# A change to a kernel

A Trainium2 kernel in raw Bass. Each change is traced through the code before it is run; then its result is given, and at the end why.

## The inputs

From the reference program:

~~~python
kernel_name = 'mk_hybrid_d1_jaxref_r8_99d317'
~~~

The reference program's inputs, by name, type and shape:

~~~text
L0_attn_a_x: float32 [16, 512, 128]
L0_attn_a_qkv_w: float32 [128, 384]
L0_attn_a_qkv_b: float32 [384]
L0_attn_a_out_w: float32 [128, 128]
L0_attn_a_out_b: float32 [128]
L0_attn_b_W_in: float32 [512, 128]
L0_attn_b_W_x: float32 [40, 256]
L0_attn_b_W_dt: float32 [256, 8]
L0_attn_b_b_dt: float32 [256]
L0_attn_b_A_log: float32 [256, 16]
L0_attn_b_W_bc: float32 [32, 256]
L0_attn_b_W_zy: float32 [256, 256]
L0_attn_b_W_mix: float32 [256, 256]
L0_attn_b_D: float32 [256]
L0_attn_b_ln_gamma: float32 [256]
L0_attn_b_ln_beta: float32 [256]
L0_attn_b_W_out: float32 [128, 256]
L0_ffn_router_w: float32 [8, 128]
L0_ffn_gate_w: float32 [8, 128, 256]
L0_ffn_gate_b: float32 [8, 256]
L0_ffn_up_w: float32 [8, 128, 256]
L0_ffn_up_b: float32 [8, 256]
L0_ffn_down_w: float32 [8, 256, 128]
L0_ffn_down_b: float32 [8, 128]
~~~

## The kernel

This version passes the check below. Parts that the changes do not touch are left out, as marked.

~~~python
from contextlib import ExitStack
import numpy as np
import concourse.bass as bass
from concourse import mybir
P = 128
F32 = mybir.dt.float32
BF16 = mybir.dt.bfloat16
U32 = mybir.dt.uint32
ALU = mybir.AluOpType
ACT = mybir.ActivationFunctionType
AX = mybir.AxisListType.X
B, T, DM = 16, 512, 128
TB = T // P
NH, HD = 16, 8
HG = 4
SCALE = HD ** -0.5
# ... lines 17 to 24 left out
DI, NS, DR = 256, 16, 8
DB = DI // P
# ... lines 27 to 50 stand in the diff
class Signal:
    def __init__(self, sem, before, turn, behind, unit=1):
        self.sem, self.n, self.unit = sem, (before, turn, behind), unit
        self.seen = [0, 0, 0]
        self.total = before + ITERS * turn + behind
    def up(self, at):
        self.seen[at.section] += 1
        return self.unit
    def count(self, at, k):
        before, turn, _ = self.n
        skipped = (0, before, before + ITERS * turn)[at.section]
        value = at.seq * (self.total * self.unit) + (skipped + k) * self.unit
        return value + at.turn * (turn * self.unit) if at.section == 1 else value
    def last(self, at):
        return self.count(at, self.seen[at.section])
def hybrid_kernel(nc, t, out):
    with ExitStack() as ctx:
        sems = []
        def sb(name, shape, dt=F32):
            return ctx.enter_context(nc.sbuf_tensor(name, shape, dt))
        def signal(name, before=0, turn=0, behind=0, unit=1):
            s = Signal(ctx.enter_context(nc.semaphore(name)), before, turn, behind, unit)
            sems.append((name, s))
            return s
        ps = ctx.enter_context(nc.psum_tensor("ps", [P, 8, 512], F32))
# ... lines 76 to 88 left out
        ident = w["ident"]
# ... lines 90 to 92 left out
        held = sb("held", [P, 32])
        gamma_s = sb("gamma_s", [P, DB])
# ... lines 95 to 103 stand in the diff
        stats = sb("stats", [P, TB, 6])
        meanvar = sb("meanvar", [P, TB, 2])
# ... lines 106 to 108 left out
        da = sb("da", [P, 2, NG, TH])
        region = da[:].rearrange("p f g t -> p (f g t)")
        used = [0]
        def piece(n):
            at, used[0] = used[0], used[0] + n
            assert used[0] <= NG * T
            return region[:, at:at + n]
        work = sb("work", [P, (NHID + PROD) * T])
# ... lines 117 to 124 stand in the diff
            return work[:, at * T:(at + n) * T].rearrange("p (k t) -> p k t", t=T)
        slots = piece(2 * TB * NH * QR // 2).bitcast(BF16).rearrange(
# ... lines 127 to 150 left out
        hid = ring(2, 4).rearrange("p (e f) t -> p e f t", f=FB)
        acc = work[:, 6 * T:7 * T].rearrange("p (b c) -> p b c", b=TB)
# ... lines 153 to 172 stand in the diff
        vn = yscT[:].rearrange("p h t -> p (h t)").rearrange("p (b d) -> p b d", b=HB)
        ytmp = sb("ytmp", [P, DB, TH])
# ... lines 175 to 179 left out
        prepared_v = ctx.enter_context(nc.semaphore("prepared_v"))
        x_loaded = signal("x_loaded", 1, unit=16)
        x_free = signal("x_free", 1)
# ... lines 183 to 189 stand in the diff
                self.std = signal(name + "_std", *n)
                self.xn = signal(name + "_xn", *(TB * k for k in n))
# ... lines 192 to 241 left out
        x_mixed_a = signal("x_mixed_a", 1)
        dl_abs = signal("dl_abs", 1)
        dl_relu = signal("dl_relu", 1)
        dl_exp = signal("dl_exp", 1)
        dl_ln = signal("dl_ln", 1)
# ... lines 247 to 253 stand in the diff
        bc_done = signal("bc_done", *front)
        ss_done = signal("ss_done", *front)
        nrm_done = signal("nrm_done", *front)
# ... lines 257 to 271 stand in the diff
        zvar = signal("zvar", *back)
        zstd = signal("zstd", *back)
        znmr = signal("znmr", *back)
        v_done = signal("v_done", *back)
        vt_done = signal("vt_done", *back)
        ytmp_done = signal("ytmp_done", 0, 2, 0)
# ... lines 278 to 282 left out
        bank = lambda n: ps[:, n, :]
# ... lines 284 to 287 left out
        half5 = ps[:, 5, :].rearrange("p (b c) -> p b c", b=HB)
        half6 = ps[:, 6, :].rearrange("p (b c) -> p b c", b=HB)
        n_loads = len(WEIGHTS) + 2
        block = ctx.enter_context(nc.Block())
        def begin_with(start, steps):
            seen = [list(s.seen) for _, s in sems]
            for step in range(steps):
                start(Place(0, 0), step)
            for (_, s), before in zip(sems, seen):
                s.seen[:] = before
        @block.sync
        def _(eng):
# ... lines 300 to 305 left out
            eng.dma_start(w_dt[DR:DR + 1, :], t["b_dt"]).then_inc(loaded, 16)
# ... lines 307 to 317 stand in the diff
            eng.dma_start(out_t[B - 1], x_out).then_inc(stored.sem, 16)
            eng.wait_ge(stored.sem, 16 * (B + 1))
# ... lines 320 to 323 left out
        def _(eng):
# ... lines 325 to 475 left out
            def ssm_inputs(at):
# ... lines 477 to 509 left out
                for cb in range(NCB):
                    if cb >= 4:
                        eng.wait_ge(da_ready.sem, da_ready.count(at, cb - 3))
# ... lines 513 to 521 left out
                eng.wait_ge(da_ready.sem, da_ready.count(at, NCB))
            def tokens(hf, tb, shift=1):
                at = (hf * HB + tb) * P + shift
                return slice(at, at + P)
            def front_x(at, hf, kf):
                if at.section or kf:
                    eng.wait_ge(c_copied.sem, c_copied.count(at, kf))
# ... lines 529 to 534 left out
            def front_y(at, hf, kf):
                eng.wait_ge(y_ready.sem, y_ready.count(at, kf + 1 if at.section else 1))
# ... lines 537 to 542 left out
                for tb in range(HB):
                    for h in range(DB):
                        mm = eng.matmul(half6[:, tb, :], yT[:, h, tokens(hf, tb)], mix_y[:, h, :],
                                        start=False, stop=(tb == HB - 1 and h == DB - 1))
# ... lines 547 to 571 stand in the diff
                    for h in range(DB):
                        mm = eng.matmul(half5[:, tb, h * P:(h + 1) * P],
                                        yscT[:, h, tb * P:(tb + 1) * P], ident[:], start=False,
                                        stop=(tb == HB - 1 and h == DB - 1))
                mm.then_inc(z_done.sem, z_done.up(at))
            def back_v(at, hf, kb):
                eng.wait_ge(v_done.sem, v_done.count(at, kb + 1))
                for h in range(DB):
                    for tb in range(HB):
                        mm = eng.transpose(ps[:, 5, h * TH + tb * P:h * TH + (tb + 1) * P],
                                           vn[:, tb, h * P:(h + 1) * P], ident[:])
# ... lines 583 to 636 stand in the diff
                            eng.wait_ge(y_ready.sem, y_ready.count(at, 1))
                            for e in range(DB):
                                gate_y(0, e)
                        back_d(at, hf)
# ... lines 641 to 647 stand in the diff
                    mm = eng.matmul(ps[:, 6 + e, hf * TH:(hf + 1) * TH],
                                    w["w_zy"][:, h, e * P:(e + 1) * P],
                                    yT[:, h, hf * TH:(hf + 1) * TH],
# ... lines 651 to 656 left out
            def ssm_output(at):
                eng.wait_ge(y_ready.sem, y_ready.count(at, 2))
# ... lines 659 to 671 left out
            with eng.Fori(0, B) as b:
                at = Place(b, 0)
# ... lines 674 to 686 stand in the diff
                mixture(at, Place(b + 1, 0))
        @block.scalar
        def _(eng):
# ... lines 690 to 693 left out
            def copy_turned(at, n, dst, src):
                eng.wait_ge(n.turned.sem, n.turned.count(at, 1))
                eng.activation(dst, src, ACT.Copy).then_inc(n.xnT.sem, n.xnT.up(at))
            def start(at, step):
# ... lines 698 to 701 left out
                if step >= 2:
# ... lines 703 to 705 left out
                    eng.activation(qk_slots[:, 0, :, s + 1:s + 3, :],
                                   qk_slots[:, 0, :, s:s + 1, :].broadcast_to([P, TB * NH, 2, HD]),
                                   ACT.Copy).then_inc(repeated_a.sem, repeated_a.up(at))
            def attention(at):
# ... lines 710 to 717 left out
                def copy_max(h):
                    eng.wait_ge(max_turned.sem, max_turned.count(at, h + 1))
                    eng.activation(heads[BIAS:BIAS + 2, h % QUAD, 0], ps[BIAS:BIAS + 2, 6, :],
                                   ACT.Copy).then_inc(max_copied.sem, max_copied.up(at))
                def exp(h, kb):
# ... lines 723 to 725 left out
                    eng.activation(probsT[:, h % HG, kb, :], bank(3 + (TB * h + kb) % 2), ACT.Exp,
                                   scale=SCALE).then_inc(exped.sem, exped.up(at))
# ... lines 728 to 745 left out
            def mixture(at, coming=None):
# ... lines 747 to 750 left out
                def silu(u):
# ... lines 752 to 755 left out
                    eng.activation(gs[:, u % 2, :], bank(u % 2), ACT.Silu,
                                                 bias=w["gate_b"][:, e, f:f + 1]
# ... lines 758 to 770 left out
            def ssm_inputs(at):
# ... lines 772 to 784 left out
                eng.activation(sp[1], sp[1], ACT.Exp, scale=-1.0).then_inc(dl_exp.sem, dl_exp.up(at))
                eng.wait_ge(dl_exp.sem, dl_exp.count(at, 1))
                eng.activation(sp[3], sp[1], ACT.Ln, bias=one[:]).then_inc(dl_ln.sem, dl_ln.up(at))
                eng.wait_ge(xmix_done.sem, xmix_done.count(at, 1))
                eng.activation(x_bc[:].rearrange("p b c -> p (b c)"), ps[:, 7, 0:P], ACT.Copy)
                eng.activation(x_mixed[:].rearrange("p b c -> p (b c)"),
                               ps[:, 0:2, :].rearrange("p k c -> p (k c)"), ACT.Copy
                               ).then_inc(x_mixed_a.sem, x_mixed_a.up(at))
# ... lines 793 to 804 stand in the diff
            def front_root(at, hf, kf):
                eng.wait_ge(ss_done.sem, ss_done.count(at, kf + 1))
                eng.activation(nrm[:], ss[:], ACT.Sqrt).then_inc(nrm_done.sem, nrm_done.up(at))
            def front_c(at, hf, kf):
                eng.wait_ge(c_rep.sem, c_rep.count(at, kf + 1))
# ... lines 810 to 851 stand in the diff
                    eng.activation(gz[:, e, :], bank(6 + e), ACT.Silu
                                   ).then_inc(z2_silu.sem, z2_silu.up(at))
            eng.wait_ge(loaded, 16 * n_loads)
            eng.activation(decay[:], w["a_log"][:], ACT.Exp).then_inc(prep_a, 1)
            eng.wait_ge(prepared, 1)
            begin_with(start, 2 + PARTS)
            with eng.Fori(0, B) as b:
                at = Place(b, 0)
# ... lines 860 to 874 stand in the diff
        def _(eng):
# ... lines 876 to 879 left out
            def moments(at, src, done, nb=TB, vchain=vchain):
                for tb in range(nb):
                    ins = eng.bn_stats(stats[:, tb, :], src[:, tb, :])
                ins.then_inc(vchain.sem, vchain.up(at))
                eng.wait_ge(vchain.sem, vchain.last(at))
                hold(eng)
                for tb in range(nb):
                    ins = eng.bn_aggr(meanvar[:, tb, :], stats[:, tb, :])
                ins.then_inc(done.sem, done.up(at))
# ... lines 889 to 891 left out
            def scale(at, n, src, chain):
                eng.wait_ge(n.std.sem, n.std.count(at, 1))
                eng.reciprocal(rstd[:], std[:]).then_inc(chain.sem, chain.up(at))
                eng.wait_ge(chain.sem, chain.last(at))
# ... lines 896 to 899 left out
            def start(at, step):
# ... lines 901 to 921 left out
                if step == 5:
# ... lines 923 to 930 left out
                    for half, (first, second, op) in enumerate(((even, odd, ALU.subtract), (odd, even, ALU.add))):
# ... lines 932 to 935 left out
                        ins = eng.tensor_tensor(r[:, half], ta, tc, op)
# ... lines 937 to 957 left out
                if step == 8:
                    for part, (low, high) in enumerate(K_SLOTS):
                        if part == PARTS - 1:
                            eng.wait_ge(part_done.sem, part_done.count(at, PARTS))
                        ins = eng.tensor_copy(
# ... lines 963 to 1013 left out
            def mixture(at, dst, ready, coming=None):
# ... lines 1015 to 1031 left out
                for tb in range(TB):
                    ins = eng.max(top[:, tb, :], rt[:, 2, tb, :])
# ... lines 1034 to 1036 left out
                for tb in range(TB):
                    ins = eng.max_index(topi[:, tb, :], top[:, tb, :], rt[:, 2, tb, :])
# ... lines 1039 to 1073 left out
                def add_expert(e):
                    eng.wait_ge(downed.sem, downed.count(at, e + 1))
                    to = dst if e == NE - 1 else acc
                    for tb in range(TB):
                        ins = eng.scalar_tensor_tensor(
# ... lines 1079 to 1104 left out
            def ssm_inputs(at):
                norm(at, n_ssm, x_res)
                eng.memset(yT[:], 0.0).then_inc(y_ready.sem, y_ready.up(at))
# ... lines 1108 to 1112 left out
                flat = delta[:].rearrange("p b c -> p (b c)")
                eng.tensor_scalar(flat, sp[1], -0.5, 1.0, ALU.mult, ALU.add
                                  ).then_inc(vchain.sem, vchain.up(at))
                eng.wait_ge(vchain.sem, vchain.last(at))
# ... lines 1117 to 1119 left out
                eng.wait_ge(vchain.sem, vchain.last(at))
                eng.tensor_tensor(sp[2], sp[2], flat, ALU.mult).then_inc(vchain.sem, vchain.up(at))
                eng.wait_ge(vchain.sem, vchain.last(at))
                eng.tensor_tensor(sp[2], sp[0], sp[2], ALU.subtract).then_inc(vchain.sem, vchain.up(at))
                eng.wait_ge(vchain.sem, vchain.last(at))
                eng.wait_ge(dl_ln.sem, dl_ln.count(at, 1))
                eng.tensor_tensor(flat, sp[2], sp[3], ALU.add).then_inc(dl_ready.sem, dl_ready.up(at))
                eng.wait_ge(dl_ready.sem, dl_ready.count(at, 1))
                front_bc(at, 0, 0)
# ... lines 1129 to 1161 stand in the diff
            def front_norm(at, hf, kf):
                eng.wait_ge(nrm_done.sem, nrm_done.count(at, kf + 1))
                eng.tensor_scalar(rn[:], nrm[:], EPS, None, ALU.max).then_inc(vchain.sem, vchain.up(at))
                eng.wait_ge(vchain.sem, vchain.last(at))
# ... lines 1166 to 1178 stand in the diff
            def back_norm(at, hf, kb):
                eng.wait_ge(zstd.sem, zstd.count(at, kb + 1))
                eng.reciprocal(rstd[:, 0:HB], std[:, 0:HB]).then_inc(vchain.sem, vchain.up(at))
                eng.wait_ge(vchain.sem, vchain.last(at))
                eng.scalar_tensor_tensor(
                    out=nmr[:, 0:HB], in0=meanvar[:, 0:HB, 0], scalar=-1.0, in1=rstd[:, 0:HB],
                    op0=ALU.mult, op1=ALU.mult).then_inc(znmr.sem, znmr.up(at))
            def back_y(at, hf, kb):
                eng.wait_ge(vt_done.sem, vt_done.count(at, kb + 1))
                eng.wait_ge(ytmp_done.sem, ytmp_done.count(at, kb + 1))
                for h in range(DB):
                    ins = eng.scalar_tensor_tensor(
                        out=yT[:, h, hf * TH + 1:(hf + 1) * TH + 1], in0=ps[:, 5, h * TH:(h + 1) * TH],
                        scalar=gamma_s[:, h:h + 1], in1=ytmp[:, h, :], op0=ALU.mult, op1=ALU.add)
                ins.then_inc(y_ready.sem, y_ready.up(at))
            def scan_unit(at, hf, ks, kb, kf):
                other = 1 - hf
                follows = kb is not None
                for p in range(NP):
# ... lines 1198 to 1207 stand in the diff
                        if p == DVE_NORM:
                            back_norm(at, other, kb)
# ... lines 1210 to 1220 stand in the diff
                    eng.wait_ge(z2_silu.sem, z2_silu.count(at, e + 1))
                    eng.tensor_tensor(gy[:, e, :], gz[:, e, :], yT[:, e, 1:T + 1], ALU.mult
# ... lines 1223 to 1231 left out
            eng.tensor_scalar(gamma_s[:], w["gamma"][:], STEP, None, ALU.mult)
            eng.tensor_scalar(beta_s[:], w["beta"][:], STEP, None, ALU.mult)
# ... lines 1234 to 1236 left out
            ins = eng.tensor_scalar(mix_y[:], w["w_mix"][:], -1.0, None, ALU.mult)
            ins.then_inc(prepared_v, 1)
            eng.wait_ge(prepared_v, 1)
# ... lines 1240 to 1249 stand in the diff
            with eng.Fori(0, B) as b:
                at = Place(b, 0)
# ... lines 1252 to 1258 left out
                with eng.Fori(0, ITERS) as i:
                    turn = Place(b, 1, i)
# ... lines 1261 to 1269 left out
        def _(eng):
            def scan_unit(at, hf, ks, ready, follows):
                if not follows:
                    eng.wait_ge(stored.sem, stored.count(at, 1))
# ... lines 1274 to 1293 stand in the diff
                scan_unit(at, 0, 0, 1, False)
                with eng.Fori(0, ITERS) as i:
                    turn = Place(b, 1, i)
# ... lines 1297 to 1303 left out
def kernel(**inputs):
# ... lines 1305 to 1313 left out
    sel = np.tile(np.eye(GC, dtype=np.float32), (NK, 1))
    arrays = {
        "x": a["L0_attn_a_x"],
        "ident": np.eye(P, dtype=np.float32), "sel": sel,
        "cosine": _rows(cosine), "sine": _rows(sine),
        "experts": wide(np.arange(NE, dtype=np.float32)),
# ... lines 1320 to 1326 stand in the diff
        "router": f("router_w").T,
# ... lines 1328 to 1343 left out
~~~

## The check

Each version is built for the chip and then run in the instruction-level simulator with its race detector on. The run must end, and the outputs must be finite and agree with the reference within bounds. A version can fail by a data race, a semaphore race, a deadlock, NaN or inf, wrong values, a read of memory that it has not written, or a refusal by the build. The simulator fills memory that was never written with NaN and refuses most reads of bytes that still belong to an earlier tile.

## Change 1, to the kernel above

~~~diff
--- before.py
+++ after.py
@@ -27,24 +27,26 @@
 GC = 32
 NK = P // GC
 NCB = DI // GC
-NMP = NS // (2 * NK)
-NP = NMP * NCB
-NG = 2 * NP
+NM = NS // NK
+NG = NM * NCB
+NP = NG // 2
+QP = NP // NM
 PROD = 8
 ITERS, STEP, EPS = 8, 0.99, 1e-5
 TH = T // 2
 HB = TH // P
 RING = (0, 1, 2, 4)
 NHID = 4
-PE_X, PE_Z, PE_V, PE_Y, PE_C, PE_D = 3, 5, 8, 10, 13, 14
+PE_X, PE_Z, PE_V, PE_Y, PE_C, PE_D = 7, 5, 8, 10, 14, 12
 DVE_VAR, DVE_NORM, DVE_Y, DVE_BC, DVE_BCN, DVE_DU = 3, 4, 6, 7, 8, 8
 FIRST_C = 4
 AHEAD = 2
 MAX_AT = 3
 PE_START, ACT_START = (1, 2, 3), (4, 7)
 DVE_START = ((1,), (2,), (3,), (4, 5), (6,), (7,), (8,), (9,))
-BATCH = NP // 4
-LAG = 2
+BATCH = 2
+NB = NP // BATCH
+LAG = 3
 class Place:
     def __init__(self, seq, section, turn=0):
         self.seq, self.section, self.turn = seq, section, turn
@@ -95,9 +97,7 @@
         beta_s = sb("beta_s", [P, DB])
         decay = sb("decay", [P, NG])
         mix_y = sb("mix_y", [P, DB, DI])
-        first_da = sb("first_da", [P, NG])
-        carry = sb("carry", [P, NG])
-        mix_yd = sb("mix_yd", [P, DB, DI])
+        hend = sb("hend", [P, NG])
         x_in = sb("x_in", [P, TB, DM])
         x_res = sb("x_res", [P, TB, DM])
         xnT = sb("xnT", [P, T])
@@ -117,8 +117,8 @@
         gate_w = sb("gate_w", [P, NE, DF])
         up_w = sb("up_w", [P, NE, DF])
         down_w = sb("down_w", [P, NE, FB, DM])
-        diag = sb("diag", [P, 2, HB, NS, P])
-        third = diag[:].rearrange("p f b n t -> p (f b n t)")
+        scan_in = sb("scan_in", [P, NM, HB, NCB, NK, GC])
+        third = scan_in[:].rearrange("p m b e k c -> p (m b e k c)")
         scr = third[:, 2048:6144]
         x_out = work[:, 8 * T:9 * T].rearrange("p (b c) -> p b c", b=TB)
         def ring(at, n):
@@ -153,20 +153,19 @@
         xT = ring(0, DB)
         yT = sb("yT", [P, DB, T + 1])
         x_mixed = sb("x_mixed", [P, TB, DI])
-        x_skip = sb("x_skip", [P, TB, DI])
+        skip_u = sb("skip_u", [P, 2, HB, DI])
         x_bc = sb("x_bc", [P, TB, 2 * NS])
         dtlow = sb("dtlow", [DR + 1, T])
         cT = dtlow[0:NE]
         delta = sb("delta", [P, TB, DI])
         sp = [scr[:, 1024 * k:1024 * (k + 1)] for k in range(4)]
-        bcs = sb("bcs", [P, HB, 2, NS])
         bcq = sb("bcq", [P, HB, 2, NS])
-        bcn = sb("bcn", [P, HB, 2, NS])
+        bcn = sb("bcn", [P, 2, HB, 2, NS])
         ss = sb("ss", [P, HB * 2])
         nrm = sb("nrm", [P, HB * 2])
         rn = sb("rn", [P, HB * 2])
         du = sb("du", [P, 2, HB, DI])
-        crep = sb("crep", [P, 2, NMP, T])
+        crep = sb("crep", [P, 2, NM, TH])
         hst = work[:, 0:NHID * T].rearrange("p (k t) -> p k t", t=T)
         prod = work[:, NHID * T:].rearrange("p (k t) -> p k t", t=T)
         yscT = sb("yscT", [P, DB, TH])
@@ -183,7 +182,7 @@
         experts_loaded = ctx.enter_context(nc.semaphore("experts_loaded"))
         out_ready = signal("out_ready", behind=1)
         stored = signal("stored", behind=1, unit=16)
-        vchain = signal("vchain", 51, 12, 20)
+        vchain = signal("vchain", 50, 12, 20)
         class Norm:
             def __init__(self, name, *n):
                 self.var = signal(name + "_var", *n)
@@ -247,7 +246,6 @@
         dl_ready = signal("dl_ready", 1)
         dl_rep = signal("dl_rep", NCB)
         da_ready = signal("da_ready", NCB)
-        da_saved = signal("da_saved", 1)
         da_cut = signal("da_cut", 1)
         y_ready = signal("y_ready", 1, 2, 2)
         front = (2, 2, 0)
@@ -257,15 +255,16 @@
         bc_normed = signal("bc_normed", *front)
         u_done = signal("u_done", *front)
         du_done = signal("du_done", *front)
+        skip_done = signal("skip_done", *front)
         c_rep = signal("c_rep", *front)
         c_copied = signal("c_copied", *front)
-        filled = signal("filled", *(NMP * n for n in front))
+        filled = signal("filled", NM + 1, 2 * NM, NM - 1)
         scan = (1, 2, 1)
         b_done = signal("b_done", *(NP * n for n in scan))
         scanned = signal("scanned", *(NP * n for n in scan))
-        carried = signal("carried", NP, NP)
+        ended = [signal(f"ended{k}", NP // NHID, NP // NHID, unit=16) for k in range(NHID)]
         prod_done = signal("prod_done", *(NP * n for n in scan))
-        nsummed = signal("nsummed", 4 - LAG, 2 * 4, 4 + LAG)
+        nsummed = signal("nsummed", NB - LAG, 2 * NB, NB + LAG)
         back = (0, 2, 2)
         ysc_copied = signal("ysc_copied", *back)
         z_done = signal("z_done", *back)
@@ -307,11 +306,28 @@
             eng.dma_start(down_b[:], t["down_b"]).then_inc(stored.sem, 16)
             for dst, name in ((gate_w, "gate_w"), (up_w, "up_w"), (down_w, "down_w")):
                 eng.dma_start(dst[:], t[name]).then_inc(experts_loaded, 16)
+            def keep_ends(at, ks):
+                for p in range(NP):
+                    eng.wait_ge(scanned.sem, scanned.count(at, NP * ks + p + 1))
+                    eng.dma_start(
+                        hend[:, 2 * p:2 * p + 2],
+                        hst[:, p % NHID, :].rearrange("p (s t) -> p s t", s=2)[:, :, TH - 1],
+                        allow_slow_non_contiguous=True).then_inc(ended[p % NHID].sem, ended[p % NHID].up(at))
+            def loop_ends(b):
+                keep_ends(Place(b, 0), 0)
+                with eng.Fori(0, ITERS) as i:
+                    keep_ends(Place(b, 1, i), 1)
             with eng.Fori(0, B - 1) as b:
+                loop_ends(b)
                 eng.wait_ge(x_free.sem, b + 1)
                 eng.dma_start(x_in[:], x_t[b + 1]).then_inc(x_loaded.sem, 16)
                 eng.wait_ge(out_ready.sem, b + 1)
                 eng.dma_start(out_t[b], x_out).then_inc(stored.sem, 16)
+            begun = [list(e.seen) for e in ended]
+            for e in ended:
+                e.seen[:] = (0, 0, 0)
+            loop_ends(B - 1)
+            assert begun == [list(e.seen) for e in ended]
             eng.wait_ge(x_free.sem, B)
             eng.dma_start(x_in[:], x_t[B - 1]).then_inc(x_loaded.sem, 16)
             eng.wait_ge(out_ready.sem, B)
@@ -547,25 +563,21 @@
                 mm.then_inc(u_done.sem, u_done.up(at))
             def front_c(at, hf, kf):
                 eng.wait_ge(bc_normed.sem, bc_normed.count(at, kf + 1))
-                eng.wait_ge(du_done.sem, du_done.count(at, kf + 1))
-                for mp in range(NMP):
-                    for m in range(2):
-                        for tb in range(HB):
-                            c = m * TH + tb * P
-                            for k in range(NK):
-                                n = 2 * NK * mp + 2 * k + m
-                                mm = eng.matmul(
-                                    ps[GC * k:GC * (k + 1), 6 + mp, c:c + P],
-                                    bcn[:, tb, 1, n:n + 1].broadcast_to([P, GC]), ident[:],
-                                    start=(m == 0 and tb == 0), stop=(m == 1 and tb == HB - 1))
+                eng.wait_ge(skip_done.sem, skip_done.count(at, kf + 1))
+                for m in range(NM):
+                    for tb in range(HB):
+                        c = m % 2 * TH + tb * P
+                        for k in range(NK):
+                            n = NK * m + k
+                            mm = eng.matmul(
+                                ps[GC * k:GC * (k + 1), 6 + m // 2, c:c + P],
+                                bcn[:, hf, tb, 1, n:n + 1].broadcast_to([P, GC]), ident[:],
+                                start=(m % 2 == 0 and tb == 0), stop=(m % 2 == 1 and tb == HB - 1))
                 mm.then_inc(c_rep.sem, c_rep.up(at))
             def back_d(at, hf):
                 for tb in range(HB):
-                    eng.matmul(half5[:, tb, :], ident[:], x_skip[:, hf * HB + tb, :],
+                    eng.matmul(half5[:, tb, :], ident[:], skip_u[:, hf, tb, :],
                                start=(tb == 0), stop=False)
-                    for h in range(DB):
-                        eng.matmul(half5[:, tb, :], yT[:, h, tokens(hf, tb)], mix_yd[:, h, :],
-                                   start=False, stop=False)
             def back_z(at, hf, kb):
                 eng.wait_ge(ysc_copied.sem, ysc_copied.count(at, kb + 1))
                 for tb in range(HB):
@@ -583,54 +595,45 @@
                 mm.then_inc(vt_done.sem, vt_done.up(at))
             def sum_states(at, ks, j):
                 eng.wait_ge(prod_done.sem, prod_done.count(at, NP * ks + BATCH * (j + 1)))
-                for m in range(2):
-                    for q in range(BATCH):
-                        p = BATCH * j + q
-                        mp, h = p // NCB, p % NCB // 4
-                        mm = eng.matmul(ps[GC * q:GC * (q + 1), 3, h * TH:(h + 1) * TH],
-                                        w["sel"][:], prod[:, p % PROD, m * TH:(m + 1) * TH],
-                                        start=(p < 4 and m == 0), stop=(mp == NMP - 1 and m == 1 and h == 1))
+                for q in range(4):
+                    p = BATCH * j + q // 2
+                    mm = eng.matmul(ps[GC * q:GC * (q + 1), 3, j % 2 * TH:(j % 2 + 1) * TH],
+                                    w["sel"][:], prod[:, p % PROD, q % 2 * TH:(q % 2 + 1) * TH],
+                                    start=(j == 0), stop=(j == NB - 1))
                 mm.then_inc(nsummed.sem, nsummed.up(at))
-            def scan_input(at, hf, ks, p):
-                mp, cb = divmod(p, NCB)
-                out = ps[:, RING[p % 4], :].rearrange("p (m t) -> p m t", m=2)
-                for tb in range(HB):
-                    for k in range(NK):
-                        n = 2 * NK * mp + 2 * k
-                        mm = eng.matmul(out[GC * k:GC * (k + 1), :, tb * P:(tb + 1) * P],
-                                        du[:, hf, tb, GC * cb:GC * (cb + 1)], diag[:, hf, tb, n:n + 2, :],
-                                        start=(tb == 0), stop=(hf == 0 and tb == HB - 1))
-                if hf == 1:
-                    eng.wait_ge(carried.sem, carried.count(at, NP * (ks - 1) + p + 1))
-                    mm = eng.matmul(out[:, :, 0], ident[:], carry[:, 2 * p:2 * p + 2],
-                                    start=False, stop=True)
+            def scan_input(at, p):
+                m, j = divmod(p, QP)
+                for s in range(2):
+                    for tb in range(HB):
+                        c = s * TH + tb * P
+                        mm = eng.transpose(ps[:, RING[p % 4], c:c + P],
+                                           scan_in[:, m, tb, 2 * j + s].rearrange("p k c -> p (k c)"),
+                                           ident[:])
                 mm.then_inc(b_done.sem, b_done.up(at))
-            def scan_unit(at, hf, ks, fills, kb, kf):
+            def scan_unit(at, hf, ks, kb, kf):
                 other = 1 - hf
                 follows = kb is not None
                 for p in range(NP):
-                    if p % NCB == 0:
-                        eng.wait_ge(filled.sem, filled.count(at, NMP * fills + p // NCB + 1))
-                    if p == 0:
-                        eng.wait_ge(du_done.sem, du_done.count(at, fills + 1))
+                    if p % QP == 0:
+                        eng.wait_ge(filled.sem, filled.count(at, NM * ks + p // QP + (0 if follows else 1)))
                     if p >= 4 or follows:
                         eng.wait_ge(scanned.sem, scanned.count(at, NP * ks + p - 3))
-                    scan_input(at, hf, ks, p)
-                    if follows and p % 4 == 0 and p // 4 < LAG:
-                        sum_states(at, ks - 1, 4 - LAG + p // 4)
-                    if p == 8 and follows:
+                    scan_input(at, p)
+                    if follows and p % 2 == 0 and p // 2 < LAG:
+                        sum_states(at, ks - 1, NB - LAG + p // 2)
+                    if p == 2 * LAG and follows:
                         eng.wait_ge(ysc_copied.sem, ysc_copied.count(at, ks + 1))
-                    if p >= 8 and p % 4 == 0:
-                        sum_states(at, ks, (p - 8) // 4)
+                    if p >= 2 * LAG and p % 2 == 0:
+                        sum_states(at, ks, (p - 2 * LAG) // 2)
                     if p == PE_X and kf is not None:
                         front_x(at, other, kf)
                     if p == PE_Z and follows:
                         back_z(at, other, kb)
                     if p == PE_V and follows:
                         back_v(at, other, kb)
-                    if p == (PE_Y if follows else 4) and kf is not None:
+                    if p == (PE_Y if follows else 8) and kf is not None:
                         front_y(at, other, kf)
-                    if p == (PE_C if follows else 11) and kf is not None:
+                    if p == PE_C and kf is not None:
                         front_c(at, other, kf)
                     if p == PE_D:
                         if kf is None:
@@ -641,7 +644,7 @@
                     if kf is None and p == PE_D - 2:
                         gate_x()
                 if kf is None:
-                    for j in range(4 - LAG, 4):
+                    for j in range(NB - LAG, NB):
                         sum_states(at, ks, j)
             def gate_y(hf, e):
                 for h in range(DB):
@@ -674,13 +677,13 @@
                 attention(at)
                 mixture(at)
                 ssm_inputs(at)
-                scan_unit(at, 0, 0, 0, None, 1)
+                scan_unit(at, 0, 0, None, 1)
                 with eng.Fori(0, ITERS) as i:
                     turn = Place(b, 1, i)
-                    scan_unit(turn, 1, 0, -1, 0, 0)
-                    scan_unit(turn, 0, 1, 0, 1, 1)
+                    scan_unit(turn, 1, 0, 0, 0)
+                    scan_unit(turn, 0, 1, 1, 1)
                 at = Place(b, 2)
-                scan_unit(at, 1, 0, -1, 0, None)
+                scan_unit(at, 1, 0, 0, None)
                 back_z(at, 1, 1)
                 back_v(at, 1, 1)
                 ssm_output(at)
@@ -793,12 +796,11 @@
                 front_root(at, 0, 0)
                 for cb in range(NCB):
                     eng.wait_ge(dl_rep.sem, dl_rep.count(at, cb + 1))
-                    for mp in range(NMP):
-                        for m in range(2):
-                            g = 2 * (NCB * mp + cb) + m
-                            ins = eng.activation(da[:, :, g, :], bank(RING[cb % 4]).rearrange(
-                                "p (f t) -> p f t", f=2), ACT.Exp,
-                                                 scale=decay[:, g:g + 1])
+                    for m in range(NM):
+                        g = NCB * m + cb
+                        ins = eng.activation(da[:, :, g, :], bank(RING[cb % 4]).rearrange(
+                            "p (f t) -> p f t", f=2), ACT.Exp,
+                                             scale=decay[:, g:g + 1])
                     ins.then_inc(da_ready.sem, da_ready.up(at))
                     if cb == FIRST_C + 1:
                         front_c(at, 0, 0)
@@ -810,42 +812,68 @@
                 eng.activation(crep[:, hf].rearrange("p m t -> p (m t)"),
                                ps[:, 6:8, :].rearrange("p k c -> p (k c)"), ACT.Copy
                                ).then_inc(c_copied.sem, c_copied.up(at))
-            def fill(at, hf, mp):
-                for n in range(2 * NK * mp, 2 * NK * (mp + 1)):
-                    for tb in range(HB):
-                        ins = eng.activation(diag[:, hf, tb, n, :], ident[:], ACT.Copy,
-                                             scale=bcn[:, tb, 0, n:n + 1])
-                ins.then_inc(filled.sem, filled.up(at))
-            def front(at, hf, kf):
-                front_root(at, hf, kf)
+            def fill(at, hf, m, tb):
+                for k in range(NK):
+                    n = NK * m + k
+                    ins = eng.activation(
+                        scan_in[:, m, tb, :, k, :], du[:, hf, tb, :].rearrange("p (e c) -> p e c", c=GC),
+                        ACT.Copy, scale=bcn[:, hf, tb, 0, n:n + 1])
+                return ins
+            def front_fill(at, hf, ks, kf):
+                eng.wait_ge(du_done.sem, du_done.count(at, kf + 1))
                 eng.wait_ge(bc_normed.sem, bc_normed.count(at, kf + 1))
-                fill(at, hf, 0)
+                eng.wait_ge(b_done.sem, b_done.count(at, NP * ks + QP))
+                fill(at, hf, 0, 0)
+                fill(at, hf, 0, 1).then_inc(filled.sem, filled.up(at))
                 front_c(at, hf, kf)
-                fill(at, hf, 1)
-            def back(at, hf, kb, last):
-                cols = slice(hf * TH + 1, (hf + 1) * TH + 1)
-                eng.wait_ge(nsummed.sem, nsummed.count(at, LAG + 4 * kb))
+            def back_sum(at, hf, kb):
+                eng.wait_ge(nsummed.sem, nsummed.count(at, LAG + NB * kb))
                 eng.activation(yscT[:].rearrange("p h t -> p (h t)"), bank(3),
                                                  ACT.Copy).then_inc(ysc_copied.sem, ysc_copied.up(at))
-                if not last:
-                    for h in range(DB):
-                        ins = eng.activation(ytmp[:, h, :], yT[:, h, cols], ACT.Identity,
-                                             bias=beta_s[:, h:h + 1], scale=1.0 - STEP)
-                    ins.then_inc(ytmp_done.sem, ytmp_done.up(at))
+            def back_keep(at, hf, kb):
+                for h in range(DB):
+                    ins = eng.activation(ytmp[:, h, :], yT[:, h, hf * TH + 1:(hf + 1) * TH + 1],
+                                         ACT.Identity, bias=beta_s[:, h:h + 1], scale=1.0 - STEP)
+                ins.then_inc(ytmp_done.sem, ytmp_done.up(at))
+            def back_root(at, hf, kb):
                 eng.wait_ge(zvar.sem, zvar.count(at, kb + 1))
                 eng.activation(std[:, 0:HB], meanvar[:, 0:HB, 1], ACT.Sqrt, bias=eps[:]
                     ).then_inc(zstd.sem, zstd.up(at))
+            def back_v(at, hf, kb):
                 eng.wait_ge(znmr.sem, znmr.count(at, kb + 1))
                 for tb in range(HB):
                     ins = eng.activation(vn[:, tb, :], half5[:, tb, :], ACT.Identity,
                                          bias=nmr[:, tb:tb + 1], scale=rstd[:, tb:tb + 1])
                 ins.then_inc(v_done.sem, v_done.up(at))
-                if last:
-                    eng.wait_ge(vt_done.sem, vt_done.count(at, kb + 1))
-                    for h in range(DB):
-                        ins = eng.activation(yT[:, h, cols], ps[:, 5, h * TH:(h + 1) * TH], ACT.Identity,
-                                             bias=w["beta"][:, h:h + 1], scale=w["gamma"][:, h:h + 1])
-                    ins.then_inc(y_ready.sem, y_ready.up(at))
+            def back_last(at, hf, kb):
+                eng.wait_ge(vt_done.sem, vt_done.count(at, kb + 1))
+                for h in range(DB):
+                    ins = eng.activation(yT[:, h, hf * TH + 1:(hf + 1) * TH + 1],
+                                         ps[:, 5, h * TH:(h + 1) * TH], ACT.Identity,
+                                         bias=w["beta"][:, h:h + 1], scale=w["gamma"][:, h:h + 1])
+                ins.then_inc(y_ready.sem, y_ready.up(at))
+            def scan_unit(at, hf, ks, kb, kf):
+                other = 1 - hf
+                eng.wait_ge(b_done.sem, b_done.count(at, NP * (ks - 1) + 2 * QP))
+                fill(at, hf, 1, 0)
+                back_sum(at, other, kb)
+                fill(at, hf, 1, 1).then_inc(filled.sem, filled.up(at))
+                if kf is not None:
+                    back_keep(at, other, kb)
+                back_root(at, other, kb)
+                eng.wait_ge(b_done.sem, b_done.count(at, NP * (ks - 1) + 3 * QP))
+                fill(at, hf, 2, 0)
+                back_v(at, other, kb)
+                fill(at, hf, 2, 1).then_inc(filled.sem, filled.up(at))
+                eng.wait_ge(b_done.sem, b_done.count(at, NP * (ks - 1) + 4 * QP))
+                fill(at, hf, 3, 0)
+                if kf is not None:
+                    front_root(at, other, kf)
+                fill(at, hf, 3, 1).then_inc(filled.sem, filled.up(at))
+                if kf is not None:
+                    front_fill(at, other, ks, kf)
+                else:
+                    back_last(at, other, kb)
             def ssm_output(at):
                 for e in range(DB):
                     eng.wait_ge(z2_done.sem, z2_done.count(at, e + 1))
@@ -860,15 +888,18 @@
                 attention(at)
                 mixture(at)
                 ssm_inputs(at)
-                front(at, 1, 1)
+                front_root(at, 1, 1)
+                front_fill(at, 1, 0, 1)
                 with eng.Fori(0, ITERS) as i:
                     turn = Place(b, 1, i)
-                    for hf in range(2):
-                        back(turn, hf, hf, False)
-                        front(turn, hf, hf)
+                    scan_unit(turn, 1, 0, 0, 0)
+                    scan_unit(turn, 0, 1, 1, 1)
                 at = Place(b, 2)
-                back(at, 0, 0, True)
-                back(at, 1, 1, True)
+                scan_unit(at, 1, 0, 0, None)
+                back_sum(at, 1, 1)
+                back_root(at, 1, 1)
+                back_v(at, 1, 1)
+                back_last(at, 1, 1)
                 ssm_output(at)
                 mixture(at, Place(b + 1, 0))
         @block.vector
@@ -1129,33 +1160,28 @@
                 front_norm(at, 0, 0)
                 front_du(at, 0, 0)
                 eng.wait_ge(bc_normed.sem, bc_normed.count(at, 1))
-                for mp in range(NMP):
-                    half = slice(2 * NK * mp, 2 * NK * (mp + 1))
+                eng.wait_ge(du_done.sem, du_done.count(at, 1))
+                for m in range(NM):
                     for tb in range(HB):
                         ins = eng.tensor_tensor(
-                            diag[:, 0, tb, half, :],
-                            ident[:].rearrange("p (o t) -> p o t", o=1).broadcast_to([P, 2 * NK, P]),
-                            bcn[:, tb, 0, half].rearrange("p (n o) -> p n o", o=1).broadcast_to([P, 2 * NK, P]),
+                            scan_in[:, m, tb],
+                            du[:, 0, tb, :].rearrange("p (e o c) -> p e o c", o=1, c=GC
+                                                      ).broadcast_to([P, NCB, NK, GC]),
+                            bcn[:, 0, tb, 0, NK * m:NK * (m + 1)].rearrange(
+                                "p (o k u) -> p o k u", o=1, u=1).broadcast_to([P, NCB, NK, GC]),
                             ALU.mult)
                     ins.then_inc(filled.sem, filled.up(at))
-                eng.wait_ge(x_mixed_a.sem, x_mixed_a.count(at, 1))
-                eng.tensor_tensor(x_skip[:], x_mixed[:],
-                                  w["skip"][:].rearrange("p (o c) -> p o c", o=1).broadcast_to([P, TB, DI]),
-                                  ALU.mult).then_inc(vchain.sem, vchain.up(at))
             def cut_decay(at):
                 eng.wait_ge(da_ready.sem, da_ready.count(at, NCB))
-                eng.tensor_copy(first_da[:], da[:, 1, :, 0]).then_inc(da_saved.sem, da_saved.up(at))
-                eng.memset(da[:, 0, :, 0], 0.0)
-                eng.wait_ge(da_saved.sem, da_saved.count(at, 1))
-                eng.memset(da[:, 1, :, 0], 0.0).then_inc(da_cut.sem, da_cut.up(at))
+                eng.memset(da[:, 0, :, 0], 0.0).then_inc(da_cut.sem, da_cut.up(at))
                 eng.wait_ge(da_cut.sem, da_cut.count(at, 1))
             def front_bc(at, hf, kf):
                 eng.wait_ge(bc_done.sem, bc_done.count(at, kf + 1))
-                eng.tensor_copy(bcs[:].rearrange("p b k n -> p (b k n)"),
-                                                 ps[:, 7, 0:HB * 2 * NS]
-                                                     ).then_inc(vchain.sem, vchain.up(at))
-                eng.wait_ge(vchain.sem, vchain.last(at))
-                eng.tensor_tensor(bcq[:], bcs[:], bcs[:], ALU.mult).then_inc(vchain.sem, vchain.up(at))
+                both = ps[:, 7, 0:HB * 2 * NS]
+                flat = bcq[:].rearrange("p b k n -> p (b k n)")
+                eng.tensor_copy(flat, both).then_inc(vchain.sem, vchain.up(at))
+                eng.wait_ge(vchain.sem, vchain.last(at))
+                eng.tensor_tensor(flat, both, flat, ALU.mult).then_inc(vchain.sem, vchain.up(at))
                 eng.wait_ge(vchain.sem, vchain.last(at))
                 eng.tensor_reduce(ss[:], bcq[:].rearrange("p b k n -> p (b k) n"),
                                                  AX, ALU.add).then_inc(ss_done.sem, ss_done.up(at))
@@ -1166,13 +1192,18 @@
                 eng.reciprocal(rn[:], rn[:]).then_inc(vchain.sem, vchain.up(at))
                 eng.wait_ge(vchain.sem, vchain.last(at))
                 eng.tensor_tensor(
-                    bcn[:].rearrange("p b k n -> p (b k) n"), bcs[:].rearrange("p b k n -> p (b k) n"),
+                    bcn[:, hf].rearrange("p b k n -> p (b k) n"),
+                    ps[:, 7, 0:HB * 2 * NS].rearrange("p (v n) -> p v n", n=NS),
                     rn[:].rearrange("p (v o) -> p v o", o=1).broadcast_to([P, HB * 2, NS]), ALU.mult
                         ).then_inc(bc_normed.sem, bc_normed.up(at))
             def front_du(at, hf, kf):
                 eng.wait_ge(u_done.sem, u_done.count(at, kf + 1))
                 eng.tensor_tensor(du[:, hf], half6, delta[:, hf * HB:(hf + 1) * HB, :],
                                                  ALU.mult).then_inc(du_done.sem, du_done.up(at))
+                eng.tensor_tensor(
+                    skip_u[:, hf], half6,
+                    w["skip"][:].rearrange("p (o c) -> p o c", o=1).broadcast_to([P, HB, DI]),
+                    ALU.mult).then_inc(skip_done.sem, skip_done.up(at))
             def back_var(at, hf, kb):
                 eng.wait_ge(z_done.sem, z_done.count(at, kb + 1))
                 moments(at, half5, zvar, HB)
@@ -1198,10 +1229,25 @@
                     eng.wait_ge(b_done.sem, b_done.count(at, NP * ks + p + 1))
                     if p >= NHID or follows:
                         eng.wait_ge(prod_done.sem, prod_done.count(at, NP * ks + p - NHID + 1))
-                    eng.tensor_tensor_scan(
-                        hst[:, p % NHID, :],
-                        da[:, hf, 2 * p:2 * p + 2, :].rearrange("p m t -> p (m t)"), bank(RING[p % 4]),
-                        0.0, ALU.mult, ALU.add).then_inc(scanned.sem, scanned.up(at))
+                    end = ended[p % NHID]
+                    if hf == 0:
+                        if p >= NHID:
+                            eng.wait_ge(end.sem, end.count(at, p // NHID))
+                        eng.tensor_tensor_scan(
+                            hst[:, p % NHID, :],
+                            da[:, 0, 2 * p:2 * p + 2, :].rearrange("p s t -> p (s t)"),
+                            bank(RING[p % 4]), 0.0, ALU.mult, ALU.add
+                            ).then_inc(scanned.sem, scanned.up(at))
+                    else:
+                        if p < NHID:
+                            eng.wait_ge(end.sem, end.count(at, 0))
+                        for s in range(2):
+                            half = slice(s * TH, (s + 1) * TH)
+                            ins = eng.tensor_tensor_scan(
+                                hst[:, p % NHID, half], da[:, 1, 2 * p + s, :],
+                                ps[:, RING[p % 4], half], hend[:, 2 * p + s:2 * p + s + 1],
+                                ALU.mult, ALU.add)
+                        ins.then_inc(scanned.sem, scanned.up(at))
                     if follows:
                         if p == DVE_VAR:
                             back_var(at, other, kb)
@@ -1210,11 +1256,11 @@
                         if p == DVE_Y and kf is not None:
                             back_y(at, other, kb)
                     if kf is not None:
-                        if p == (DVE_BC if follows else 4):
+                        if p == (DVE_BC if follows else 6):
                             front_bc(at, other, kf)
-                        if p == (DVE_BCN if follows else 5):
+                        if p == (DVE_BCN if follows else 7):
                             front_norm(at, other, kf)
-                        if p == (DVE_DU if follows else 6):
+                        if p == (DVE_DU if follows else 8):
                             front_du(at, other, kf)
             def ssm_output(at):
                 for e in range(DB):
@@ -1240,10 +1286,6 @@
             for h in range(DB):
                 ins = eng.tensor_tensor(mix_y[:, h, h * P:(h + 1) * P], mix_y[:, h, h * P:(h + 1) * P],
                                         ident[:], ALU.add)
-            ins.then_inc(prepared_v, 1)
-            eng.wait_ge(prepared_v, 2)
-            for h in range(DB):
-                ins = eng.tensor_tensor(mix_yd[:, h, :], mix_y[:, h, :], w["skip"][:], ALU.mult)
             ins.then_inc(prepared, 1)
             eng.wait_ge(prepared, 1)
             begin_with(start, 10)
@@ -1274,20 +1316,16 @@
                     eng.wait_ge(da_cut.sem, da_cut.count(at, 1))
                 for p in range(NP):
                     eng.wait_ge(scanned.sem, scanned.count(at, NP * ks + p + 1))
-                    if hf == 0:
-                        eng.tensor_tensor(
-                            carry[:, 2 * p:2 * p + 2],
-                            hst[:, p % NHID, :].rearrange("p (m t) -> p m t", m=2)[:, :, TH - 1],
-                            first_da[:, 2 * p:2 * p + 2], ALU.mult
-                                ).then_inc(carried.sem, carried.up(at))
                     if p == 0:
                         eng.wait_ge(c_copied.sem, c_copied.count(at, ready))
                     if p % BATCH == 0 and (p >= PROD or follows):
                         eng.wait_ge(nsummed.sem, nsummed.count(
-                            at, 4 * ks + (p - PROD) // BATCH + 1 + (LAG if follows else 0)))
-                    eng.tensor_tensor(prod[:, p % PROD, :], hst[:, p % NHID, :],
-                                      crep[:, hf, p // NCB, :], ALU.mult
-                                      ).then_inc(prod_done.sem, prod_done.up(at))
+                            at, NB * ks + (p - PROD) // BATCH + 1 + (LAG if follows else 0)))
+                    eng.tensor_tensor(
+                        prod[:, p % PROD, :].rearrange("p (s t) -> p s t", s=2),
+                        hst[:, p % NHID, :].rearrange("p (s t) -> p s t", s=2),
+                        crep[:, hf, p // QP, :].rearrange("p (o t) -> p o t", o=1).broadcast_to([P, 2, TH]),
+                        ALU.mult).then_inc(prod_done.sem, prod_done.up(at))
             eng.wait_ge(loaded, 16 * n_loads)
             with eng.Fori(0, B) as b:
                 at = Place(b, 0)
@@ -1320,7 +1358,7 @@
         "qkv_w": a["L0_attn_a_qkv_w"], "qkv_b": wide(a["L0_attn_a_qkv_b"]),
         "out_w": a["L0_attn_a_out_w"], "out_b": wide(a["L0_attn_a_out_b"]),
         "w_in": b("W_in").T, "w_x": _rows(b("W_x").T),
-        "a_log": b("A_log").reshape(NCB, GC, NMP, NK, 2).transpose(3, 1, 2, 0, 4).reshape(P, NG),
+        "a_log": b("A_log").reshape(NCB, GC, NM, NK).transpose(3, 1, 2, 0).reshape(P, NG),
         "w_bc": _rows(b("W_bc").T), "w_zy": _rows(b("W_zy").T), "w_mix": _rows(b("W_mix").T),
         "skip": wide(b("D")), "gamma": b("ln_gamma").reshape(DB, P).T,
         "beta": b("ln_beta").reshape(DB, P).T, "w_out": _rows(b("W_out").T),
~~~

### Trace

1. Hunks in order.
 - Constants: NM = 16/4 = 4, NCB = 8, NG = 32, NP = 16, QP = 4, BATCH 2, NB 8, LAG 3; PE_X 7, PE_C 14, PE_D 12.
 - Buffers: `hend` replaces `first_da`/`carry`; `mix_yd` goes; `scan_in` replaces `diag`; `skip_u` replaces `x_skip`; `bcs` goes; `bcn` gets a half index; `crep` is [P,2,4,256].
 - Signals: `vchain` 50; `da_saved` and `carried` go; `skip_done` and four `ended` (unit 16) come; `filled` (5,8,3); `nsummed` (5,16,11).
 - Sync: `keep_ends` DMAs from `hst` to `hend`.
 - PE: `front_c`, `back_d`, `sum_states` (bank 3), `scan_input` (ring banks, transposes), `scan_unit` with new waits.
 - ACT: `da` index order, `fill`, `front_fill`, split back stages, new `scan_unit`.
 - DVE: fills of half 0, `cut_decay`, `front_bc`/`front_norm` from bank 7, `front_du` plus `skip_u`, split scans with an `hend` initial value.
 - GpSimd: carry multiply removed, `prod` waits and broadcast `crep`. Host: `a_log` layout.

2. Space and layout. `scan_in` is 4·2·8·4·32 = 8192 fp32, and `diag` was 2·2·16·128 = 8192. `crep` stays at 2048 elements. `bcn` gains 64 elements, while `mix_yd`, `bcs` and others go. The total shrinks.

3. Group order. The host gives g = NCB·m + cb on partition 32k + c. ACT writes `g = NCB * m + cb`. `scan_input` takes m, j = divmod(p, 4) and block 2j + s, so g = 8m + 2j + s = 2p + s, which is the slice the scan reads. `crep[:, hf, p // QP, :]` is m. The mapping agrees.

4. `sum_states`. With p = 2j + q//2, cb = 4·(j % 2) + q, so quadrant q and column half j % 2 are right. `start=(j == 0)` clears each quadrant's bits once. j = 1 writes columns 256 to 511 with clear bits and so overwrites. The sum is right.

5. `hend` and `ended`. In a half-0 unit, p = 4 waits `end.count(at, 1)`, so the DMA reading slot 0 at p = 0 has landed before the slot is rewritten, and one semaphore never has two DMAs in flight. At turn 0, half 1 waits `count(at, 0)` = 4·16, which covers p = 0, 4, 8, 12 of section 0. The next DMA into `hend` waits `scanned` 16 + p + 1, after half 1's reads. Does the repeated `loop_ends(B - 1)` double the tallies? `e.seen[:] = (0, 0, 0)` prevents it. This closes.

6. `vchain`. The removed `x_skip` multiply carried one increment in section 0, giving 51 to 50. `front_bc` still raises it twice and `front_norm` keeps its increments. The constant agrees.

7. `filled` totals. Section 0: DVE raises it four times and ACT's `front_fill(at, 1, 0, 1)` once, 5. Could ACT's increment stand in for a DVE one? ACT first waits `du_done` 2, which DVE raises at p = 8 of its scan loop, behind its four fills on a strict FIFO queue. A turn: 3 + 1 per unit, twice, 8. Section 2: 3. The totals agree.

8. Overwrites of `scan_in`. ACT's fill of m = 1 waits `b_done` NP·(ks−1) + 8, the previous unit's first eight inputs; m = 2 waits 12, m = 3 waits 16. `front_fill` waits 4 of the current unit. Each slab has been read before it is rewritten.

9. Section 0 progress. PE p = 0, 4, 8, 12 wait `filled` 1 to 4, all from DVE. `front_x` at p = 7 needs `scanned` 4 only, and DVE blocks after scan 6 in `front_bc` until `front_y` arrives. `front_y` at 8 meets `front_du` at 8. `front_c` at 14 then finds `skip_done` 2. The sums run at p = 6, 8, 10, 12, 14 as j = 0 to 4, so `nsummed` is 5 for b = 0. ACT then raises `filled` to 5. The section ends.

10. Section 1, turn 0, half 1, ks = 0 on PE. At p = 0 the wait is `filled.count(at, 0)` = 5, met; after `scan_input(at, 0)` the test `p % 2 == 0 and p // 2 < LAG` runs j = 5, so `nsummed` = 6. At p = 2 it runs j = 6, `nsummed` = 7. At p = 4, `p % QP == 0` comes first: `filled.count(at, NM * ks + p // QP + 0)` = 5 + 1 = 6. Only after that wait and `scan_input(at, 4)` would j = 7 be issued.

11. ACT in the same unit. It waits `b_done` 8 (met), runs `fill(at, hf, 1, 0)` with no increment, then `back_sum`: `eng.wait_ge(nsummed.sem, nsummed.count(at, LAG + NB * kb))` with kb = 0, that is 5 + 3 = 8. Only behind it stands `fill(at, hf, 1, 1).then_inc(filled.sem, ...)`, the increment to 6.

12. Is there another source for either? `filled` is raised by DVE only in `ssm_inputs`, and by ACT in `front_fill` and `scan_unit`. The `front_fill` before the loop already gave the fifth. `nsummed` is raised only by PE's `sum_states`. PE holds at 7 and waits for `filled` 6; ACT holds at `filled` 5 and waits for `nsummed` 8. The ACT queue is strict FIFO and PE cannot pass its own wait. A cycle stands, independent of timing.

13. Could the count be off by one, so that 7 sums suffice? LAG = 3 sums are carried over (j = 5, 6, 7), issued at p = 0, 2, 4, and `back_sum` copies the whole of bank 3, so it truly needs all three. In the earlier shape, two carried sums were issued at p = 0 and 4, and PE waited at p = 0 and 8 for slabs that ACT had filled in the previous `front`, so no such cycle existed.

14. Remaining places. `front_norm` reads bank 7 before `bc_normed`, and `front_c` waits for it. The DVE operations take one PSUM input each. `back_d` drops the `yT` product because `skip_u` multiplies the mixed value itself. The DMA moves two strided elements per partition under its slow-access flag; the Trainium skill does not say anything about that flag.

15. Weighing. Data mapping, tallies and DMA ordering hold on the printed lines. The wait cycle between PE at p = 4 and ACT's `back_sum` is met in the first turn of the first sequence on every schedule, with nothing found ahead of it. The forecast is a hang.

Verdict before the run: it deadlocks (chance of passing: 3 in 100).

### Result

The version deadlocked.

~~~text
DeadlockException: Deadlock detected!
simulate(): machine quiescent with 14 timeline(s) still parked — deadlock:
  Core 0: PE waits for ACT, ACT waits for PE.
  The program has branches, so an instruction said to be still to come may never run.
  Core 0: PE is stuck at I-6226 (FusedRegOps, just before kernel.py:609): filled (Sem190) is 5 and must be >= 6. ACT I-3484 (Activation, kernel.py:818) adds 1 on each pass of its loop, and ACT is stuck in that loop at I-3512; 15 m
~~~

## Trying a fix

Steps 10 to 13 found this fault. The message's `filled` at 5, needing 6, is PE's wait at p = 4; ACT stands in `back_sum`. The message is cut. The slab's increment must not sit behind that wait, so both fills go first; later slabs need only earlier PE work.

~~~diff
--- before.py
+++ after.py
@@ -857,6 +857,6 @@
                 eng.wait_ge(b_done.sem, b_done.count(at, NP * (ks - 1) + 2 * QP))
                 fill(at, hf, 1, 0)
+                fill(at, hf, 1, 1).then_inc(filled.sem, filled.up(at))
                 back_sum(at, other, kb)
-                fill(at, hf, 1, 1).then_inc(filled.sem, filled.up(at))
                 if kf is not None:
                     back_keep(at, other, kb)
~~~

ACT now raises `filled` to 6 after waiting only for the previous unit's inputs. PE passes p = 4 and issues j = 7, which releases `back_sum`; `back_z` at p = 5 follows it. Slabs 2 and 3 wait for work PE issues before p = 8 and p = 12. No count or space total moves. The remaining risk is a race or wrong value that the hang hid, perhaps in left-out lines. Chance of passing: 86 in 100.

The patched version passed the check.

The pass confirms that raising `filled` ahead of `back_sum` ends the deadlock; the patched version was not run on a chip. It cures the cycle and gives up placing the bank 3 copy between the two fills. By the code, issuing j = 7 on PE before its wait at p = 4 should also serve. "later slabs need only earlier PE work" is false: `back_v` and `front_root` also wait for DVE's `znmr` and `ss_done`. That the PE work behind `ss_done` is issued before p = 12 rests on left-out lines, where `bc_done` is raised.

## Why change 1 failed

The deciding rule, that a queue does not pass its own wait, follows from the code and the result. Before the change, ACT's `front` filled every slab of a half ahead of the unit that read it, so no fill stood behind that unit's carried sums. The Trainium skill's page on debugging hangs lists unsatisfiable semaphore waits as a cause of hangs, so a chip would hang too (not run).

The trace in hindsight. The forecast was right. Steps 10 and 11 decided it and hold, and the message confirms PE's side of step 10. It does not name the semaphore that ACT waits for, so `nsummed` comes from the code. Step 12 rules out another source for either count, and step 13 rightly finds that all three carried sums are needed.

One clause of step 9 is false: `front_x` does not need `scanned` 4 only, since with kf = 1 it also waits for `c_copied` 1. ACT raises that in `ssm_inputs`, so the clause does not change the forecast. Steps 9 and 14 lean partly on left-out lines: the bodies of `front_x` and `front_y`, and the mixed value in `half6`. The patched version's pass settles in the simulator the doubts of steps 3 to 9 and 14 on data mapping, `ended`, `vchain` and the strided DMA, since it keeps those lines. It settles nothing about the chip.

To carry over. When a change makes one engine refill a buffer inside the unit that consumes it, list the waits and increments of the engines involved in program order, and check that no increment needed ahead of a refill stands, directly or through another engine, behind the consumer's wait for that refill.
